# A change to a kernel

A Trainium2 kernel in raw Bass. Each change is traced through the code before it is run; then its result is given, and at the end why.

## The inputs

The reference program's inputs, by name, type and shape:

~~~text
x: float32 [16, 256, 256]
ctx_1024: float32 [16, 120, 256]
mask_BxSxS2_ik1: int32 [16, 256, 120]
L0_xattn_Wq: float32 [256, 256]
L0_xattn_Wkv: float32 [256, 512]
L0_ffn_W1: float32 [8, 256, 1024]
L0_ffn_b1: float32 [8, 1024]
L0_ffn_W2: float32 [8, 1024, 256]
L0_ffn_b2: float32 [8, 256]
L0_ffn_gate_W: float32 [256, 8]
L0_ffn_shared_W: float32 [256, 256]
L0_ffn_shared_b: float32 [256]
L0_ffn_gamma: float32 [256]
L0_ffn_beta: float32 [256]
L1_xattn_Wq: float32 [256, 256]
L1_xattn_Wk: float32 [256, 256]
L1_xattn_Wv: float32 [256, 256]
L1_ffn_weight: float32 [256, 256]
L1_ffn_bias: float32 [256]
~~~

## The kernel

This version passes the check below. Parts that the changes do not touch are left out, as marked.

~~~python
from contextlib import ExitStack
import numpy as np
import concourse.bass as bass
from concourse import mybir
from concourse.bass import IndirectOffsetOnAxis
F32 = mybir.dt.float32
BF16 = mybir.dt.bfloat16
I32 = mybir.dt.int32
U32 = mybir.dt.uint32
ALU = mybir.AluOpType
ACT = mybir.ActivationFunctionType
AX = mybir.AxisListType
P = 128
B, S, D = 16, 256, 256
TOK = B * S
TILES = TOK // P
KC = D // P
CTX = 120
# ... lines 19 to 21 left out
E, HID = 8, 1024
HB = HID // P
SLOT_TILES = 2 * TILES + E - 1
ROWS_Y = 2 * TOK
EPS = 1e-5
MASKED = -1.0e9
# ... lines 28 to 37 left out
def ge(eng, sem, value):
    if isinstance(value, int) and value <= 0:
        return
    eng.wait_ge(sem, value)
def ge_alone(eng, sem, value, met):
    if isinstance(value, int):
        ge(eng, sem, value)
        return
    eng.lower_val(value)
    eng.wait_ge(*met)
    eng.wait_ge(sem, value)
# ... lines 49 to 51 left out
        if debug is not None and name in debug:
            return debug[name]
        return nc.dram_tensor(name, shape, dt).ap()
    x2_d = scratch("x2_rows", (TOK, D))
    xn2_d = scratch("xn2_rows", (TOK, D))
    sh_d = scratch("shared_rows", (TOK, D))
# ... lines 58 to 60 left out
        def sb(name, shape, dt=F32, stack=outer):
            return stack.enter_context(nc.sbuf_tensor(name, shape, dt))
        def sem(name):
            return outer.enter_context(nc.semaphore(name))
        ident = sb("ident", [P, P])
        eps_c = sb("eps_c", [P, 1])
        weights12 = sb("weights12", [P, TILES, 2])
# ... lines 68 to 89 left out
def attention_phase(nc, sem, ident, eps_c, shared, logits, w1_sb, s_w1, x, ctx, wq0, wkv0,
                    w1, gate_w, shared_w, shared_b, x2_d, xn2_d):
    st = ExitStack()
    with st:
        def sb(name, shape, dt=F32):
            return st.enter_context(nc.sbuf_tensor(name, shape, dt))
        def ps(name, shape, dt=F32):
            return st.enter_context(nc.psum_tensor(name, shape, dt))
        SG = D + E
        wq = sb("a_wq", [P, KC, D])
# ... lines 100 to 106 left out
        xnT = sb("a_xnT", [P, KC, S])
        ctx_t = sb("a_ctx", [P, D])
        ctxT = sb("a_ctxT", [P, KC, CTX])
        qT = sb("a_qT", [P, KC, S])
        kT = sb("a_kT", [P, KC, CTX])
# ... lines 112 to 119 left out
        x2 = [sb(f"a_x2_{u}", [P, D]) for u in range(2)]
# ... lines 121 to 134 left out
        xnT_ps = S_ps[0][:, 0, :].rearrange("p (k n) -> p k n", k=KC)
        v_ps = S_ps[0][0:CTX, 0, 0:D]
        k_ps = S_ps[0][:, 0, 0:KC * CTX].rearrange("p (k n) -> p k n", k=KC)
        ctxT_ps = S_ps[0][:, 1, 0:KC * CTX].rearrange("p (k n) -> p k n", k=KC)
        q_ps = S_ps[0][:, 1, :].rearrange("p (k n) -> p k n", k=KC)
        s_wq, s_wkv, s_wsg, s_sbb = (sem(f"a_{n}_loaded") for n in ("wq", "wkv", "wsg", "sb"))
# ... lines 141 to 143 left out
        s_ctx = sem("a_ctx_loaded")
# ... lines 145 to 151 left out
        s_xnT_p = sem("a_xnT_psum")
        s_xnT = sem("a_xnT_ready")
        s_ctxT_p = sem("a_ctxT_psum")
        s_ctxT = sem("a_ctxT_ready")
        s_k_p = sem("a_k_psum")
        s_k = sem("a_k_ready")
        s_kbd = sem("a_kbd_ready")
        s_q_p = sem("a_q_psum")
        s_q = sem("a_q_ready")
# ... lines 161 to 173 left out
        s_x2 = sem("a_x2_ready")
# ... lines 175 to 188 left out
        def batches(eng, body):
            body(0)
            body(1)
            with eng.Fori(2, B - 2) as b:
                body(b)
            body(B - 2)
            body(B - 1)
        def exists(n, limit=TILES):
            return not isinstance(n, int) or 0 <= n < limit
        with nc.Block() as block:
# ... lines 199 to 309 left out
                def body(b):
                    if exists(b + 1, B):
                        ln1(b + 1)
                    if exists(2 * b - 1):
                        ln2(2 * b - 1)
                    if exists(b + 1, B):
                        key_blocks(b + 1)
                    ln2(2 * b)
# ... lines 318 to 320 left out
            def _(pe):
# ... lines 322 to 334 left out
                def project(b):
# ... lines 336 to 356 left out
                def scores(u, h):
                    for r in range(2):
                        rows = slice(64 * r, 64 * r + 64)
                        i = pe.matmul(S_ps[h][:, r, 0:4 * CTX], qT[rows, h, u * P:(u + 1) * P],
                                      kbd[rows, h].rearrange("p j c -> p (j c)"),
                                      start=True, stop=True)
                    i.then_inc(s_S, 1)
                def turn_probs(t, q):
                    pe.wait_ge(s_exp, 2 * t + q // 2 + 1)
                    ge(pe, s_T, 4 * t + q - 1)
                    for j in range(4):
                        i = pe.transpose(T_ps[q % 2][0:CTX, j * P:(j + 1) * P],
                                         pr[q // 2][:, 4 * (q % 2) + j, :], ident[:])
                    i.then_inc(s_T_p, 1)
                def weigh(t, q):
                    pe.wait_ge(s_T, 4 * t + q + 1)
                    for j in range(4):
                        i = pe.matmul(O_ps[VB * j:VB * (j + 1), q * P:(q + 1) * P],
                                      vaug[0:CTX, 4 * q + j, :], pT[q % 2][0:CTX, j, :],
                                      start=True, stop=True, skip_group_check=True)
                    i.then_inc(s_pv, 1)
# ... lines 378 to 450 left out
            def _(dve):
# ... lines 452 to 485 left out
                def combine(t, u):
# ... lines 487 to 534 left out
            def _(act):
# ... lines 536 to 549 left out
                def keep_inputs(b):
                    act.wait_ge(s_xnT_p, b + 1)
                    act.copy(xnT[:], xnT_ps).then_inc(s_xnT, 1)
                    act.wait_ge(s_ctxT_p, b + 1)
                    act.copy(ctxT[:], ctxT_ps).then_inc(s_ctxT, 1)
                def keep_projected(b):
                    act.wait_ge(s_k_p, b + 1)
                    ge(act, s_kbd, b)
                    act.copy(kT[:], k_ps).then_inc(s_k, 1)
                    act.wait_ge(s_q_p, b + 1)
                    act.copy(qT[:], q_ps).then_inc(s_q, 1)
# ... lines 561 to 574 left out
                def keep_oT(t):
                    act.wait_ge(s_pv, 4 * t + 4)
                    ge(act, s_ob, t)
                    act.copy(oT[:].rearrange("p q n -> p (q n)"), O_ps[:, :]).then_inc(s_oT, 1)
# ... lines 579 to 618 left out
def routing_phase(nc, sem, w2_sb, w2, s_w2, shared, logits, weights12, gather_idx,
                  scatter_idx, tile_expert, sh_d):
    st = ExitStack()
    with st:
        def sb(name, shape, dt=F32):
            return st.enter_context(nc.sbuf_tensor(name, shape, dt))
        def ps(name, shape, dt=F32):
            return st.enter_context(nc.psum_tensor(name, shape, dt))
        TE = TILES * E
        NS = SLOT_TILES
# ... lines 629 to 650 left out
        nt = [sb(f"r_ntiles{i}", [P, E]) for i in range(5)]
# ... lines 652 to 669 left out
        s_g = sem("r_shared_gelu")
        s_sh = sem("r_shared_stored")
# ... lines 672 to 680 left out
        with nc.Block() as block:
# ... lines 682 to 701 left out
            def _(dve):
# ... lines 703 to 711 left out
                dve.tensor_tensor(pb[:], lg, over_e(mx[:]), ALU.subtract).then_inc(s_shift, 1)
# ... lines 713 to 739 left out
                src = 0
                n = 1
                while n < TILES:
# ... lines 743 to 745 left out
                    src = 1 - src
# ... lines 747 to 803 left out
            def _(act):
# ... lines 805 to 809 left out
                for n in range(2):
                    act.activation(shared[:, n * half:(n + 1) * half],
                                   shared[:, n * half:(n + 1) * half], ACT.Gelu).then_inc(s_g, 1)
# ... lines 813 to 835 left out
            def _(sp):
                half = TILES // 2
                for n in range(2):
                    sp.wait_ge(s_g, n + 1)
                    sp.dma_start(sh_d[n * half * P:(n + 1) * half * P, :]
                                 .rearrange("(t p) d -> p t d", p=P),
                                 shared[:, n * half * D:(n + 1) * half * D]
                                 .rearrange("p (t d) -> p t d", d=D)).then_inc(s_sh, 16)
                sp.wait_ge(s_sh, 32)
def expert_phase(nc, sem, ident, w1_sb, w2_sb, b1_bc, b2_bc, s_w1, s_w2, s_b12, b1, b2,
                 gather_idx, scatter_idx, tile_expert, xn2_d, y_d):
    st = ExitStack()
    with st:
        def sb(name, shape, dt=F32):
            return st.enter_context(nc.sbuf_tensor(name, shape, dt))
        def ps(name, shape, dt=F32):
            return st.enter_context(nc.psum_tensor(name, shape, dt))
        NS = SLOT_TILES
# ... lines 854 to 875 left out
        s_hT = sem("b_hiddenT_ready")
        s_y_p = sem("b_y_psum")
# ... lines 878 to 886 stand in the diff
            @block.sync
            def _(sp):
# ... lines 889 to 893 left out
            def _(pool):
                def gather(n, i):
                    ge_alone(pool, s_xT_p, n - 1, (s_b12, 32))
                    ge(pool, s_x[i], 8 * (n - i))
                    pool.tensor_copy(gi[i][:], gather_idx[:, bass.ds(n, 1)]).then_inc(s_gi, 1)
# ... lines 899 to 901 left out
                def scatter(n, i):
                    ge_alone(pool, s_y_st[i], 8 * (n - i), (s_b12, 32))
                    pool.tensor_copy(si[i][:], scatter_idx[:, bass.ds(n, 1)]).then_inc(s_si, 1)
# ... lines 905 to 911 left out
                def body(n, i, first, last):
                    if not (isinstance(n, int) and n >= NS - 2):
                        gather(n + 2, i)
                    if not first:
                        scatter(n - 1, 1 - i)
                    if last:
                        scatter(n, i)
                tiles(pool, body)
                pool.wait_ge(s_y_st[0], 16 * ((NS + 1) // 2))
                pool.wait_ge(s_y_st[1], 16 * (NS // 2))
            @block.tensor
            def _(pe):
                def turn_rows(n, i):
                    pe.wait_ge(s_x[i], 8 * (n - i) + 16)
                    ge(pe, s_xT, n)
                    for k in range(KC):
                        j = pe.transpose(x_ps[:, k * P:(k + 1) * P], xg[i][:, k * P:(k + 1) * P],
                                         ident[:])
                    j.then_inc(s_xT_p, 1)
# ... lines 931 to 977 left out
            def _(dve):
# ... lines 979 to 989 left out
                def finish(n, i, e):
                    dve.wait_ge(s_y_p, n + 1)
                    ge(dve, s_y_st[i], 8 * (n - i))
                    dve.tensor_tensor(y[i][:], y_ps[:], b2_bc[:, bass.ds(e * D, D)], ALU.add
                                      ).then_inc(s_y, 1)
# ... lines 995 to 1001 left out
                def body(n, i, first, last):
                    keep_hiddenT(n, 0)
                    keep_hiddenT(n, 1)
                    if not last:
                        e = expert_of(n + 1)
                        bias_hidden(n + 1, 0, e)
                        bias_hidden(n + 1, 1, e)
                    finish(n, i, expert_of(n))
                tiles(dve, body)
            @block.scalar
            def _(act):
# ... lines 1013 to 1016 left out
                def keep_rowsT(n):
                    act.wait_ge(s_xT_p, n + 1)
                    ge(act, s_h_p, 2 * n)
                    act.copy(xT[:], x_ps[:]).then_inc(s_xT, 1)
# ... lines 1021 to 1024 left out
                def body(n, i, first, last):
                    if not last:
                        gelu(n + 1, 0)
                        gelu(n + 1, 1)
                        if not (isinstance(n, int) and n == NS - 2):
                            keep_rowsT(n + 2)
                tiles(act, body)
def second_phase(nc, sem, ident, eps_c, weights12, x2_d, sh_d, y_d, ctx, mask, gamma, beta,
                 wq1, wk1, wv1, ffn_w, ffn_b, out):
    st = ExitStack()
    with st:
        def sb(name, shape, dt=F32):
            return st.enter_context(nc.sbuf_tensor(name, shape, dt))
        def ps(name, shape, dt=F32):
            return st.enter_context(nc.psum_tensor(name, shape, dt))
        T2 = [P, 2, D]
# ... lines 1041 to 1068 stand in the diff
        nmax = sb("c_nmax", [P, 2])
        pr = sb("c_probs", [P, 2, CTX])
        psum_ = sb("c_prob_sum", [P, 2])
        rs = sb("c_rs", [P, 2])
        pT = sb("c_probsT", [P, 2, P])
        x4 = [sb(f"c_x4_{i}", T2) for i in range(2)]
        xn4 = sb("c_xn4", T2)
# ... lines 1076 to 1078 left out
        vq = sb("c_vq", T2)
        ex = sb("c_exp", T2)
        mg = sb("c_magic", T2)
        sq = sb("c_shifted", T2)
        rq = sb("c_rounded", T2)
        xd = sb("c_xd", T2)
        xdT = sb("c_xdT", [P, 2, KC, P])
        x4b = sb("c_x4b", T2)
        o = sb("c_out", T2)
        ln = {}
# ... lines 1089 to 1104 stand in the diff
        o_ps = ps("c_o_ps", T2)
        xdT_ps = ps("c_xdT_ps", [P, 2, KC, P])
        f_ps = ps("c_f_ps", T2)
# ... lines 1108 to 1118 stand in the diff
        s_acc = sem("c_experts_summed")
        s_gm = sem("c_gamma_applied")
        s_x2b = sem("c_x2_beta")
        s_x3 = sem("c_x3_ready")
        s_xnT_p = sem("c_xnT_psum")
# ... lines 1124 to 1137 stand in the diff
        s_mx = sem("c_max_ready")
        s_e = sem("c_probs_ready")
        s_pT_p = sem("c_probsT_psum")
# ... lines 1141 to 1143 left out
        s_x4 = sem("c_x4_ready")
# ... lines 1145 to 1147 left out
        s_vq = sem("c_vq_ready")
# ... lines 1149 to 1156 left out
        s_x4b = sem("c_x4_bias")
        s_o = sem("c_out_ready")
# ... lines 1159 to 1171 stand in the diff
            dve.wait_ge(s_am, n + 1)
            ge(dve, s_xd, n)
            dve.tensor_scalar(sc[:], am[:], 1.0 / QMAX, TINY, ALU.mult, ALU.max
# ... lines 1175 to 1179 left out
        def per_block(a):
            return a[:].unsqueeze(2).broadcast_to([P, 2 * NB, BLK])
        def to_blocks(pool, src, n):
            pool.wait_ge(s_rsc, n + 1)
            ge(pool, s_sq, n)
            pool.tensor_tensor(blocks(vq), src, per_block(rsc), ALU.mult).then_inc(s_vq, 1)
        def magic(dve, n):
            dve.wait_ge(s_vq, n + 1)
            dve.tensor_scalar(ex[:].bitcast(U32), vq[:].bitcast(U32), 0x7F800000, None,
                              ALU.bitwise_and).then_inc(s_ex, 1)
            dve.wait_ge(s_ex, n + 1)
            dve.tensor_scalar(mg[:], ex[:], 1.0, ROUND3, ALU.max, ALU.mult).then_inc(s_mg, 1)
        def round_blocks(dve, dst, n):
            dve.wait_ge(s_mg, n + 1)
            dve.scalar_tensor_tensor(out=sq[:], in0=vq[:], scalar=TIE, in1=mg[:], op0=ALU.add,
                                     op1=ALU.add).then_inc(s_sq, 1)
            dve.wait_ge(s_sq, n + 1)
            dve.tensor_tensor(rq[:], sq[:], mg[:], ALU.subtract).then_inc(s_rq, 1)
            dve.wait_ge(s_rq, n + 1)
            ge(dve, s_xdT_p, n)
            dve.tensor_tensor(blocks(dst), blocks(rq), per_block(sc), ALU.mult).then_inc(s_xd, 1)
# ... lines 1201 to 1348 stand in the diff
                    dve.scalar_tensor_tensor(out=z[:], in0=z_ps, scalar=float(D) ** -0.5,
                                             in1=keep[:], op0=ALU.mult, op1=ALU.mult
                                             ).then_inc(s_z1, 1)
                    dve.wait_ge(s_z1, n + 1)
                    dve.tensor_tensor(z[:], z[:], bias[:], ALU.add).then_inc(s_z2, 1)
                    dve.wait_ge(s_z2, n + 1)
                    dve.tensor_reduce(nmax[:], z[:], AX.X, ALU.max, negate=True).then_inc(s_mx, 1)
                def attended(n, i):
                    dve.wait_ge(s_e, n + 1)
                    dve.reciprocal(rs[:], psum_[:]).then_inc(s_rs, 1)
# ... lines 1359 to 1364 stand in the diff
                                                     op0=ALU.mult, op1=ALU.add)
                    a.then_inc(s_x4, 1)
                    dve.wait_ge(s_x4, n + 1)
                    stats(dve, Q, x4[i], n)
                def finish(n):
                    dve.wait_ge(s_f_p, n + 1)
                    dve.wait_ge(s_x4b, n + 1)
                    ge(dve, s_ost, 16 * n)
                    dve.tensor_tensor(o[:], x4b[:], f_ps[:], ALU.add).then_inc(s_o, 1)
                dve.wait_ge(s_fw, 16)
                quantise_scales(dve, fw[:], 0)
# ... lines 1376 to 1421 stand in the diff
                    ge(act, s_rs, n)
                    for u in range(2):
                        a = act.activation(pr[:, u, :], z[:, u, :], ACT.Exp, bias=nmax[:, u:u + 1],
                                           accum_out=psum_[:, u:u + 1])
                    a.then_inc(s_e, 1)
                def keep_probsT(n):
                    act.wait_ge(s_pT_p, n + 1)
                    ge(act, s_o_p, n)
                    act.copy(pT[0:CTX], pT_ps).then_inc(s_pT, 1)
                def keep_xdT(n):
                    act.wait_ge(s_xdT_p, n + 2)
# ... lines 1433 to 1463 stand in the diff
            def _(pe):
                def turn_quantised(src, n):
                    pe.wait_ge(s_xd, n + 1)
                    if isinstance(n, int) and n == 1:
                        pe.wait_ge(s_wdT, 1)
                    elif not isinstance(n, int) or n > 1:
                        pe.wait_ge(s_xdT, n - 1)
                    for u in range(2):
                        for k in range(KC):
                            j = pe.transpose(xdT_ps[:, u, k, :], src[:, u, k * P:(k + 1) * P],
                                             ident[:])
                    j.then_inc(s_xdT_p, 1)
                def linear(n):
                    pe.wait_ge(s_xdT, n + 1)
                    ge(pe, s_o, n)
                    for u in range(2):
                        for k in range(KC):
# ... lines 1481 to 1493 stand in the diff
                        for u in range(2):
                            j = pe.transpose(xnT_ps[:, k, u * P:(u + 1) * P],
# ... lines 1496 to 1535 stand in the diff
                    for u in range(2):
# ... lines 1537 to 1552 stand in the diff
_INS = ["x", "ctx_1024", "mask_BxSxS2_ik1", "L0_xattn_Wq", "L0_xattn_Wkv", "L0_ffn_W1",
        "L0_ffn_b1", "L0_ffn_W2", "L0_ffn_b2", "L0_ffn_gate_W", "L0_ffn_shared_W",
        "L0_ffn_shared_b", "L0_ffn_gamma", "L0_ffn_beta", "L1_xattn_Wq", "L1_xattn_Wk",
        "L1_xattn_Wv", "L1_ffn_weight", "L1_ffn_bias"]
def kernel(**inputs):
# ... lines 1558 to 1561 left out
    for name in _INS:
        a = np.ascontiguousarray(inputs[name])
# ... lines 1564 to 1570 left out
~~~

## The check

Each version is built for the chip and then run in the instruction-level simulator with its race detector on. The run must end, and the outputs must be finite and agree with the reference within bounds. A version can fail by a data race, a semaphore race, a deadlock, NaN or inf, wrong values, a read of memory that it has not written, or a refusal by the build. The simulator fills memory that was never written with NaN and refuses most reads of bytes that still belong to an earlier tile. The race detector takes semaphore waits and drains, with what follows from them, as order. Queue order serves between TensorE's matmuls and transposes, except in the row-tile case below; on another engine it does not order a compute instruction's write after an earlier compute instruction's read, whatever the distance. It also counts as data races, when nothing orders them, two engines on one PSUM bank and 32-partition quadrant, reads included; two matmuls from different row tiles of one tiling mode into one bank and quadrant; and two Pool instructions in which different Q7 cores both read or both write the same 16 partitions, the cores being counted from each operand's start partition. A wait on an engine's compute instruction covers its earlier compute instructions. Most reads of SBUF or PSUM bytes last written under another tensor's name are refused, padding included.

## Change 1, to the kernel above

~~~diff
--- before.py
+++ after.py
@@ -878,9 +878,11 @@
         s_y = sem("b_y_ready")
         def tiles(eng, body):
             body(0, 0, True, False)
-            with eng.Fori(0, (NS - 3) // 2) as g:
-                body(2 * g + 1, 1, False, False)
-                body(2 * g + 2, 0, False, False)
+            body(1, 1, False, False)
+            body(2, 0, False, False)
+            with eng.Fori(0, (NS - 5) // 2) as g:
+                body(2 * g + 3, 1, False, False)
+                body(2 * g + 4, 0, False, False)
             body(NS - 2, 1, False, False)
             body(NS - 1, 0, False, True)
         with nc.Block() as block:
@@ -1041,28 +1043,29 @@
         wq = sb("c_wq", [P, KC, D])
         wk = sb("c_wk", [P, KC, D])
         wv = sb("c_wv", [P, KC, D])
+        wqT = sb("c_wqT", [P, KC, D])
+        wkT = sb("c_wkT", [P, KC, D])
+        wkq = sb("c_wkq", [P, KC, D])
         fw = sb("c_fw", T2)
         fwd = sb("c_fwd", T2)
         wdT = sb("c_wdT", [P, KC, D])
         gam = sb("c_gamma", [P, D])
         bet = sb("c_beta", [P, D])
         fb = sb("c_fb", [P, D])
-        yk = sb("c_yk", [P, 2, 2, D])
-        sh = sb("c_sh", T2)
-        x2 = sb("c_x2", T2)
-        w12 = sb("c_w12", [P, 2, 2])
+        yk = [sb(f"c_yk{i}", [P, 2, 2, D]) for i in range(2)]
+        sh = [sb(f"c_sh{i}", T2) for i in range(2)]
+        x2 = [sb(f"c_x2_{i}", T2) for i in range(2)]
+        w12 = [sb(f"c_w12_{i}", [P, 2, 2]) for i in range(2)]
         acc = sb("c_acc", T2)
         nrm = sb("c_nrm", T2)
         x3 = [sb(f"c_x3_{i}", T2) for i in range(2)]
         xn3 = sb("c_xn3", T2)
-        ctx_t = sb("c_ctx", [P, D])
+        ctx_t = [sb(f"c_ctx{i}", [P, D]) for i in range(2)]
         ctxT = sb("c_ctxT", [P, KC, CTX])
-        kT = sb("c_kT", [P, KC, CTX])
+        gT = sb("c_gT", [P, KC, CTX])
         vv = sb("c_v", [P, D])
         xnT = sb("c_xnT", [P, KC, S])
-        qT = sb("c_qT", [P, KC, S])
-        mk = sb("c_mask", [P, 2, CTX], I32)
-        off = sb("c_off", [P, 2, CTX])
+        mk = [sb(f"c_mask{i}", [P, 2, CTX], I32) for i in range(2)]
         keep = sb("c_keep", [P, 2, CTX])
         bias = sb("c_bias", [P, 2, CTX])
         z = sb("c_z", [P, 2, CTX])
@@ -1089,16 +1092,17 @@
         for n in ("l", "m", "q"):
             ln[n] = dict(bn=sb(f"c_{n}bn", [P, 2, 6]), mv=sb(f"c_{n}mv", [P, 2, 2]),
                          y=sb(f"c_{n}y", [P, 2]), nt=sb(f"c_{n}nt", [P, 2, 2]),
-                         s_bn=sem(f"c_{n}_bn"), s_st=sem(f"c_{n}_stats"), s_ln=sem(f"c_{n}_log"),
+                         nb=sb(f"c_{n}nb", [P, 2]),
+                         s_st=sem(f"c_{n}_stats"),
                          s_y=sem(f"c_{n}_guess"), s_nt=sem(f"c_{n}_newton"),
                          s_n=sem(f"c_{n}_normalised"))
         L, M, Q = ln["l"], ln["m"], ln["q"]
         xnT_ps = ps("c_xnT_ps", [P, KC, S])
-        q_ps = ps("c_q_ps", [P, KC, S])
+        w_ps = ps("c_w_ps", [P, KC, D])
         kv_ps = ps("c_kv_ps", [P, 512])
         ctxT_ps = kv_ps[:, 0:KC * CTX].rearrange("p (k c) -> p k c", k=KC)
         v_ps = kv_ps[0:CTX, D:2 * D]
-        k_ps = ps("c_k_ps", [P, KC, CTX])
+        g_ps = ps("c_g_ps", [P, KC, CTX])
         zp_ps = ps("c_zp_ps", [P, 512])
         z_ps = zp_ps[:, 0:2 * CTX].rearrange("p (u c) -> p u c", u=2)
         pT_ps = zp_ps[0:CTX, 256:512].rearrange("p (u n) -> p u n", u=2)
@@ -1108,11 +1112,11 @@
         s_w = sem("c_attention_weights")
         s_fw = sem("c_ffn_weight")
         s_vec = sem("c_vectors")
-        s_yk = sem("c_yk_loaded")
-        s_sh = sem("c_sh_loaded")
-        s_x2 = sem("c_x2_loaded")
-        s_ctx = sem("c_ctx_loaded")
-        s_mk = sem("c_mask_loaded")
+        s_yk = [sem(f"c_yk{i}_loaded") for i in range(2)]
+        s_sh = [sem(f"c_sh{i}_loaded") for i in range(2)]
+        s_x2 = [sem(f"c_x2{i}_loaded") for i in range(2)]
+        s_ctx = [sem(f"c_ctx{i}_loaded") for i in range(2)]
+        s_mk = [sem(f"c_mask{i}_loaded") for i in range(2)]
         s_w12 = sem("c_w12_ready")
         s_a1 = sem("c_first_choice_scaled")
         s_a2 = sem("c_second_choice_added")
@@ -1124,14 +1128,16 @@
         s_xnT = sem("c_xnT_ready")
         s_ctxT_p = sem("c_ctxT_psum")
         s_ctxT = sem("c_ctxT_ready")
-        s_k_p = sem("c_k_psum")
-        s_k = sem("c_k_ready")
+        s_g_p = sem("c_g_psum")
+        s_g = sem("c_g_ready")
         s_v_p = sem("c_v_psum")
         s_v = sem("c_v_ready")
-        s_q_p = sem("c_q_psum")
-        s_q = sem("c_q_ready")
-        s_off = sem("c_mask_off")
-        s_mb = sem("c_mask_ready")
+        s_wT_p = sem("c_weightsT_psum")
+        s_wT = sem("c_weightsT_ready")
+        s_kq_p = sem("c_wkq_psum")
+        s_kq = sem("c_wkq_ready")
+        s_keep = sem("c_mask_keep")
+        s_mb = sem("c_mask_bias")
         s_z_p = sem("c_z_psum")
         s_z1 = sem("c_z_kept")
         s_z2 = sem("c_z_masked")
@@ -1159,13 +1165,15 @@
         s_ost = sem("c_out_stored")
         s_wdT = sem("c_wdT_ready")
         def batches(eng, body):
-            body(0, True, False, False, 0)
-            body(1, True, True, False, 1)
-            with eng.Fori(0, (B - 2) // 2) as g:
-                body(2 * g + 2, True, True, True, 0)
-                body(2 * g + 3, True, True, True, 1)
-            body(B, False, True, True, 0)
-            body(B + 1, False, False, True, 1)
+            for n in range(4):
+                body(n, n % 2)
+            with eng.Fori(0, (B - 6) // 2) as g:
+                body(2 * g + 4, 0)
+                body(2 * g + 5, 1)
+            for n in range(B - 2, B + 3):
+                body(n, n % 2)
+        def exists(n):
+            return not isinstance(n, int) or 0 <= n < B
         def quantise_scales(dve, src, n):
             dve.tensor_reduce(am[:], src.rearrange("p u (g c) -> p (u g) c", c=BLK), AX.X,
                               ALU.max, apply_absolute_value=True).then_inc(s_am, 1)
@@ -1201,148 +1209,151 @@
         def stats(dve, g, src, n):
             for u in range(2):
                 i = dve.bn_stats(g["bn"][:, u, :], src[:, u, :])
-            i.then_inc(g["s_bn"], 1)
-            ge_alone(dve, g["s_bn"], n + 1, (s_vec, 48))
+            i.then_inc(g["s_st"], 1)
+            ge_alone(dve, g["s_st"], 2 * n + 1, (s_vec, 48))
             for u in range(2):
                 i = dve.bn_aggr(g["mv"][:, u, :], g["bn"][:, u, :])
             i.then_inc(g["s_st"], 1)
         def guess(act, g, n):
-            act.wait_ge(g["s_st"], n + 1)
+            act.wait_ge(g["s_st"], 2 * n + 2)
             act.activation(g["y"][:], g["mv"][:, :, 1], ACT.Ln, bias=eps_c[:]
-                           ).then_inc(g["s_ln"], 1)
-            act.wait_ge(g["s_ln"], n + 1)
+                           ).then_inc(g["s_y"], 1)
+            act.wait_ge(g["s_y"], 2 * n + 1)
             act.activation(g["y"][:], g["y"][:], ACT.Exp, scale=-0.5).then_inc(g["s_y"], 1)
         def newton(pool, g, n):
             a, c = g["nt"][:, :, 0], g["nt"][:, :, 1]
             ge(pool, g["s_n"], n)
-            pool.wait_ge(g["s_y"], n + 1)
+            pool.wait_ge(g["s_y"], 2 * n + 2)
             pool.tensor_tensor(a, g["y"][:], g["y"][:], ALU.mult)
+            pool.tensor_scalar(g["nb"][:], g["mv"][:, :, 0], -1.0, None, ALU.mult)
             pool.tensor_scalar(c, g["mv"][:, :, 1], EPS, -0.5, ALU.add, ALU.mult
                                ).then_inc(g["s_nt"], 1)
-            pool.wait_ge(g["s_nt"], 4 * n + 1)
+            pool.wait_ge(g["s_nt"], 5 * n + 1)
             pool.tensor_tensor(a, a, c, ALU.mult).then_inc(g["s_nt"], 1)
-            ge_alone(pool, g["s_nt"], 4 * n + 2, (s_vec, 48))
+            ge_alone(pool, g["s_nt"], 5 * n + 2, (s_vec, 48))
             pool.tensor_scalar(a, a, 1.5, None, ALU.add).then_inc(g["s_nt"], 1)
-            pool.wait_ge(g["s_nt"], 4 * n + 3)
+            pool.wait_ge(g["s_nt"], 5 * n + 3)
             pool.tensor_tensor(a, a, g["y"][:], ALU.mult).then_inc(g["s_nt"], 1)
-        def normalise(dve, g, dst, src, n):
-            dve.wait_ge(g["s_nt"], 4 * n + 4)
+            pool.wait_ge(g["s_nt"], 5 * n + 4)
+            pool.tensor_tensor(g["nb"][:], a, g["nb"][:], ALU.mult).then_inc(g["s_nt"], 1)
+        def normalise(act, g, dst, src, n):
+            act.wait_ge(g["s_nt"], 5 * n + 5)
             for u in range(2):
-                i = dve.tensor_scalar(dst[:, u, :], src[:, u, :], g["mv"][:, u, 0:1],
-                                      g["nt"][:, u, 0:1], ALU.subtract, ALU.mult)
+                i = act.activation(dst[:, u, :], src[:, u, :], ACT.Identity,
+                                   bias=g["nb"][:, u:u + 1], scale=g["nt"][:, u, 0:1])
             i.then_inc(g["s_n"], 1)
         with nc.Block() as block:
             @block.sync
             def _(sp):
-                def rows(a, b, tail="p u d"):
+                def rows(a, b):
                     return a[bass.ds(b * S, S), :].rearrange("(u p) d -> p u d", p=P)
-                def load(n):
-                    ge(sp, s_a2, n)
-                    sp.dma_start(yk[:].rearrange("p u k d -> p u (k d)"),
+                def load(n, i):
+                    ge(sp, s_a2, n - 1)
+                    sp.dma_start(yk[i][:].rearrange("p u k d -> p u (k d)"),
                                  y_d.rearrange("(t k) d -> t (k d)", k=2)[bass.ds(n * S, S), :]
-                                 .rearrange("(u p) d -> p u d", p=P)).then_inc(s_yk, 16)
-                    ge(sp, s_acc, n)
-                    sp.dma_start(sh[:], rows(sh_d, n)).then_inc(s_sh, 16)
-                    ge(sp, s_x3, n)
-                    sp.dma_start(x2[:], rows(x2_d, n)).then_inc(s_x2, 16)
-                def load_attention(n):
-                    ge(sp, s_ctxT_p, n)
-                    sp.dma_start(ctx_t[0:CTX, :], ctx[bass.ds(n, 1)].rearrange("o p d -> (o p) d")
-                                 ).then_inc(s_ctx, 16)
-                    ge(sp, s_off, n)
-                    sp.dma_start(mk[:], mask[bass.ds(n, 1)]
-                                 .rearrange("o (u p) c -> p (o u) c", p=P)).then_inc(s_mk, 16)
-                def store(n):
-                    sp.wait_ge(s_o, n + 1)
-                    sp.dma_start(rows(out, n), o[:]).then_inc(s_ost, 16)
-                load(0)
+                                 .rearrange("(u p) d -> p u d", p=P)).then_inc(s_yk[i], 16)
+                    ge(sp, s_acc, n - 1)
+                    sp.dma_start(sh[i][:], rows(sh_d, n)).then_inc(s_sh[i], 16)
+                    ge(sp, s_x3, n - 1)
+                    sp.dma_start(x2[i][:], rows(x2_d, n)).then_inc(s_x2[i], 16)
+                def load_attention(n, i):
+                    ge(sp, s_ctxT_p, n - 1)
+                    sp.dma_start(ctx_t[i][0:CTX, :], ctx[bass.ds(n, 1)]
+                                 .rearrange("o p d -> (o p) d")).then_inc(s_ctx[i], 16)
+                    ge(sp, s_keep, n - 1)
+                    sp.dma_start(mk[i][:], mask[bass.ds(n, 1)]
+                                 .rearrange("o (u p) c -> p (o u) c", p=P)).then_inc(s_mk[i], 16)
+                load(0, 0)
                 sp.dma_start(fw[:], ffn_w.rearrange("(u p) d -> p u d", p=P)).then_inc(s_fw, 16)
                 for dst, src in ((gam, gamma), (bet, beta), (fb, ffn_b)):
                     sp.dma_start(dst[:], src.partition_broadcast(P)).then_inc(s_vec, 16)
-                load_attention(0)
-                for dst, src in ((wk, wk1), (wv, wv1), (wq, wq1)):
+                load_attention(0, 0)
+                for dst, src in ((wk, wk1), (wq, wq1), (wv, wv1)):
                     sp.dma_start(dst[:], src.rearrange("(k p) n -> p k n", p=P)).then_inc(s_w, 16)
-                def body(n, one, two, three, i):
-                    if one and not (isinstance(n, int) and n == B - 1):
-                        if isinstance(n, int):
-                            load(n + 1)
-                            load_attention(n + 1)
-                        else:
-                            load(n + 1)
-                            load_attention(n + 1)
-                    if three:
-                        store(n - 2)
-                body(0, True, False, False, 0)
-                body(1, True, True, False, 1)
-                with sp.Fori(2, B - 1) as n:
-                    body(n, True, True, True, 0)
-                store(B - 3)
-                store(B - 2)
-                store(B - 1)
+                def body(n, i):
+                    if exists(n + 1):
+                        load(n + 1, 1 - i)
+                        load_attention(n + 1, 1 - i)
+                    if exists(n - 3):
+                        sp.wait_ge(s_o, n - 2)
+                        sp.dma_start(rows(out, n - 3), o[:]).then_inc(s_ost, 16)
+                batches(sp, body)
                 sp.wait_ge(s_ost, 16 * B)
             @block.gpsimd
             def _(pool):
-                def stage_one(n, i):
-                    ge(pool, s_acc, n)
-                    pool.tensor_copy(w12[:], weights12[:, bass.ds(2 * n, 2), :]
+                def keep_weights(n, i):
+                    ge(pool, s_a2, n - 1)
+                    pool.tensor_copy(w12[i][:], weights12[:, bass.ds(2 * n, 2), :]
                                      ).then_inc(s_w12, 1)
-                def stage_one_norm(n, i):
-                    newton(pool, L, n)
-                    pool.wait_ge(s_x2, 16 * n + 16)
+                def add_beta(n, i):
+                    pool.wait_ge(s_x2[i], 8 * (n - i) + 16)
                     if isinstance(n, int) and n == 0:
                         pool.wait_ge(s_vec, 48)
-                    pool.tensor_tensor(x2[:], x2[:], bet[:].unsqueeze(1).broadcast_to(T2), ALU.add
+                    pool.tensor_tensor(x2[i][:], x2[i][:],
+                                       bet[:].unsqueeze(1).broadcast_to(T2), ALU.add
                                        ).then_inc(s_x2b, 1)
+                def times_gamma(n):
+                    pool.wait_ge(L["s_n"], n + 1)
+                    pool.tensor_tensor(nrm[:], nrm[:], gam[:].unsqueeze(1).broadcast_to(T2),
+                                       ALU.mult).then_inc(s_gm, 1)
+                def mask_bias(n):
+                    ge_alone(pool, s_keep, n + 1, (s_vec, 48))
+                    ge(pool, s_z2, n)
+                    pool.tensor_scalar(bias[:], keep[:], -MASKED, MASKED, ALU.mult, ALU.add
+                                       ).then_inc(s_mb, 1)
+                def add_bias(n, i):
+                    pool.wait_ge(s_x4, n + 1)
+                    ge(pool, s_o, n)
+                    pool.tensor_tensor(x4b[:], x4[i][:], fb[:].unsqueeze(1).broadcast_to(T2),
+                                       ALU.add).then_inc(s_x4b, 1)
+                keep_weights(0, 0)
                 to_blocks(pool, blocks(fw), 0)
-                def body(n, one, two, three, i):
-                    if one:
-                        stage_one(n, i)
-                    if three:
+                def body(n, i):
+                    if exists(n + 1):
+                        keep_weights(n + 1, 1 - i)
+                    if exists(n - 1):
+                        mask_bias(n - 1)
+                    if exists(n - 2):
+                        add_bias(n - 2, i)
+                    if exists(n):
+                        add_beta(n, i)
+                    if exists(n - 2):
                         to_blocks(pool, blocks(xn4), n - 1)
-                    if one:
-                        stage_one_norm(n, i)
-                    if three:
-                        ge(pool, s_o, n - 2)
-                        pool.tensor_tensor(x4b[:], x4[i][:], fb[:].unsqueeze(1).broadcast_to(T2),
-                                           ALU.add).then_inc(s_x4b, 1)
-                    if one:
+                    if exists(n):
+                        newton(pool, L, n)
+                        times_gamma(n)
                         newton(pool, M, n)
-                    if two:
+                    if exists(n - 1):
                         newton(pool, Q, n - 1)
                 batches(pool, body)
             @block.vector
             def _(dve):
-                def combine(n):
+                def combine(n, i):
                     dve.wait_ge(s_a1, n + 1)
                     for u in range(2):
-                        a = dve.scalar_tensor_tensor(out=acc[:, u, :], in0=yk[:, u, 1, :],
-                                                     scalar=w12[:, u, 1:2], in1=acc[:, u, :],
+                        a = dve.scalar_tensor_tensor(out=acc[:, u, :], in0=yk[i][:, u, 1, :],
+                                                     scalar=w12[i][:, u, 1:2], in1=acc[:, u, :],
                                                      op0=ALU.mult, op1=ALU.add)
                     a.then_inc(s_a2, 1)
                     dve.wait_ge(s_a2, n + 1)
-                    dve.wait_ge(s_sh, 16 * n + 16)
-                    dve.scalar_tensor_tensor(out=acc[:], in0=sh[:], scalar=0.5, in1=acc[:],
+                    dve.wait_ge(s_sh[i], 8 * (n - i) + 16)
+                    dve.scalar_tensor_tensor(out=acc[:], in0=sh[i][:], scalar=0.5, in1=acc[:],
                                              op0=ALU.mult, op1=ALU.add).then_inc(s_acc, 1)
                     dve.wait_ge(s_acc, n + 1)
                     stats(dve, L, acc, n)
                 def residual(n, i):
-                    normalise(dve, L, nrm, acc, n)
-                    dve.wait_ge(L["s_n"], n + 1)
-                    dve.tensor_tensor(nrm[:], nrm[:], gam[:].unsqueeze(1).broadcast_to(T2),
-                                      ALU.mult).then_inc(s_gm, 1)
                     dve.wait_ge(s_gm, n + 1)
                     dve.wait_ge(s_x2b, n + 1)
                     ge(dve, M["s_n"], n - 1)
-                    dve.tensor_tensor(x3[i][:], nrm[:], x2[:], ALU.add).then_inc(s_x3, 1)
+                    dve.tensor_tensor(x3[i][:], nrm[:], x2[i][:], ALU.add).then_inc(s_x3, 1)
                     dve.wait_ge(s_x3, n + 1)
                     stats(dve, M, x3[i], n)
-                def mask_terms(n):
-                    dve.wait_ge(s_mk, 16 * n + 16)
-                    dve.tensor_scalar(off[:], mk[:], 0.0, None, ALU.is_equal).then_inc(s_off, 1)
+                def mark(n, i):
+                    dve.wait_ge(s_mk[i], 8 * (n - i) + 16)
+                    ge(dve, s_mb, n)
+                    dve.tensor_scalar(keep[:], mk[i][:], 0.0, None, ALU.not_equal
+                                      ).then_inc(s_keep, 1)
                 def masked(n):
-                    dve.wait_ge(s_off, n + 1)
-                    dve.tensor_scalar(keep[:], off[:], -1.0, 1.0, ALU.mult, ALU.add)
-                    dve.tensor_scalar(bias[:], off[:], MASKED, None, ALU.mult).then_inc(s_mb, 1)
                     dve.wait_ge(s_z_p, n + 1)
                     dve.wait_ge(s_mb, n + 1)
                     ge(dve, s_e, n)
@@ -1359,6 +1370,7 @@
                     dve.wait_ge(s_rs, n + 1)
                     dve.wait_ge(s_o_p, n + 1)
                     ge(dve, s_x4b, n - 1)
+                    ge(dve, Q["s_n"], n)
                     for u in range(2):
                         a = dve.scalar_tensor_tensor(out=x4[i][:, u, :], in0=o_ps[:, u, :],
                                                      scalar=rs[:, u:u + 1], in1=x3[i][:, u, :],
@@ -1376,46 +1388,50 @@
                 magic(dve, 0)
                 round_blocks(dve, fwd, 0)
                 dve.wait_ge(s_vec, 48)
-                def body(n, one, two, three, i):
-                    if one:
-                        combine(n)
-                    if three:
-                        ge(dve, s_vq, n - 1)
-                        normalise(dve, Q, xn4, x4[i], n - 2)
+                def body(n, i):
+                    if exists(n):
+                        combine(n, i)
+                    if exists(n - 3):
+                        finish(n - 3)
+                    if exists(n - 2):
                         dve.wait_ge(Q["s_n"], n - 1)
                         quantise_scales(dve, xn4[:], n - 1)
-                    if two:
-                        mask_terms(n - 1)
+                    if exists(n - 1):
                         masked(n - 1)
-                    if one:
+                    if exists(n - 2):
+                        magic(dve, n - 1)
+                        round_blocks(dve, xd, n - 1)
+                    if exists(n):
                         residual(n, i)
-                    if three:
-                        magic(dve, n - 1)
-                    if three:
-                        round_blocks(dve, xd, n - 1)
-                    if two:
+                    if exists(n - 1):
                         attended(n - 1, 1 - i)
-                    if one:
-                        ge(dve, s_xnT_p, n)
-                        normalise(dve, M, xn3, x3[i], n)
-                    if three:
-                        finish(n - 2)
+                    if exists(n):
+                        mark(n, i)
                 batches(dve, body)
             @block.scalar
             def _(act):
-                def keep_inputs(n):
+                def scale_first(n, i):
+                    act.wait_ge(s_w12, n + 1)
+                    act.wait_ge(s_yk[i], 8 * (n - i) + 16)
+                    ge(act, L["s_n"], n)
+                    for u in range(2):
+                        a = act.mul(acc[:, u, :], yk[i][:, u, 0, :], w12[i][:, u, 0:1])
+                    a.then_inc(s_a1, 1)
+                def keep_xnT(n):
+                    act.wait_ge(s_xnT_p, n + 1)
+                    ge(act, s_z_p, n)
+                    act.copy(xnT[:], xnT_ps[:]).then_inc(s_xnT, 1)
+                def keep_context(n):
                     act.wait_ge(s_ctxT_p, n + 1)
                     ge(act, s_v_p, n)
                     act.copy(ctxT[:], ctxT_ps).then_inc(s_ctxT, 1)
-                    act.wait_ge(s_xnT_p, n + 1)
-                    act.copy(xnT[:], xnT_ps[:]).then_inc(s_xnT, 1)
-                    act.wait_ge(s_k_p, n + 1)
-                    act.copy(kT[:], k_ps[:]).then_inc(s_k, 1)
+                def keep_projected(n):
+                    act.wait_ge(s_g_p, n + 1)
+                    ge(act, s_z_p, n)
+                    act.copy(gT[:], g_ps[:]).then_inc(s_g, 1)
                     act.wait_ge(s_v_p, n + 1)
                     ge(act, s_o_p, n)
                     act.copy(vv[0:CTX, :], v_ps).then_inc(s_v, 1)
-                    act.wait_ge(s_q_p, n + 1)
-                    act.copy(qT[:], q_ps[:]).then_inc(s_q, 1)
                 def exps(n):
                     act.wait_ge(s_mx, n + 1)
                     ge(act, s_pT_p, n)
@@ -1433,31 +1449,44 @@
                     ge(act, s_f_p, n)
                     act.copy(xdT[:], xdT_ps[:]).then_inc(s_xdT, 1)
                 load_exp_and_log(nc, act)
+                act.wait_ge(s_wT_p, 1)
+                act.copy(wkT[:], xnT_ps[:]).then_inc(s_wT, 1)
+                act.wait_ge(s_wT_p, 2)
+                act.copy(wqT[:], w_ps[:]).then_inc(s_wT, 1)
+                act.wait_ge(s_kq_p, 1)
+                act.copy(wkq[:], o_ps[:]).then_inc(s_kq, 1)
+                scale_first(0, 0)
                 act.wait_ge(s_xdT_p, 1)
                 act.copy(wdT[:].rearrange("p k (u n) -> p u k n", u=2), xdT_ps[:]
                          ).then_inc(s_wdT, 1)
-                def scale_first(n):
-                    act.wait_ge(s_w12, n + 1)
-                    act.wait_ge(s_yk, 16 * n + 16)
-                    ge(act, L["s_n"], n)
-                    for u in range(2):
-                        a = act.mul(acc[:, u, :], yk[:, u, 0, :], w12[:, u, 0:1])
-                    a.then_inc(s_a1, 1)
-                def body(n, one, two, three, i):
-                    if one:
-                        scale_first(n)
-                    if two:
-                        keep_inputs(n - 1)
-                    if one:
+                def body(n, i):
+                    if exists(n) and not (isinstance(n, int) and n == 0):
+                        scale_first(n, i)
+                    if exists(n - 1):
+                        ge(act, s_xnT_p, n - 1)
+                        normalise(act, M, xn3, x3[1 - i], n - 1)
+                    if exists(n - 2):
+                        ge(act, s_vq, n - 1)
+                        normalise(act, Q, xn4, x4[i], n - 2)
+                    if exists(n - 1):
+                        keep_xnT(n - 1)
+                    if exists(n):
                         guess(act, L, n)
-                    if two:
+                        keep_context(n)
+                    if exists(n - 1):
                         exps(n - 1)
+                    if exists(n):
+                        ge(act, s_x3, n)
+                        normalise(act, L, nrm, acc, n)
+                    if exists(n - 1):
                         keep_probsT(n - 1)
-                    if one:
+                    if exists(n):
+                        keep_projected(n)
+                    if exists(n - 2):
+                        keep_xdT(n - 2)
+                    if exists(n):
                         guess(act, M, n)
-                    if three:
-                        keep_xdT(n - 2)
-                    if two:
+                    if exists(n - 1):
                         guess(act, Q, n - 1)
                 batches(act, body)
             @block.tensor
@@ -1481,13 +1510,27 @@
                             j = pe.matmul(f_ps[:, u, :], xdT[:, u, k, :], wdT[:, k, :],
                                           start=(k == 0), stop=(k == KC - 1))
                     j.then_inc(s_f_p, 1)
-                def inputs(n):
-                    pe.wait_ge(s_ctx, 16 * n + 16)
+                def turn_weights(dst, src):
+                    for m in range(KC):
+                        for k in range(KC):
+                            j = pe.transpose(dst[:, m, k * P:(k + 1) * P],
+                                             src[:, k, m * P:(m + 1) * P], ident[:])
+                    j.then_inc(s_wT_p, 1)
+                def weights_product():
+                    pe.wait_ge(s_wT, 2)
+                    for k in range(KC):
+                        for m in range(KC):
+                            j = pe.matmul(o_ps[:, k, :], wkT[:, m, k * P:(k + 1) * P],
+                                          wqT[:, m, :], start=(m == 0), stop=(m == KC - 1))
+                    j.then_inc(s_kq_p, 1)
+                def turn_context(n, i):
+                    pe.wait_ge(s_ctx[i], 8 * (n - i) + 16)
                     ge(pe, s_ctxT, n)
                     for k in range(KC):
-                        j = pe.transpose(ctxT_ps[:, k, :], ctx_t[0:CTX, k * P:(k + 1) * P],
+                        j = pe.transpose(ctxT_ps[:, k, :], ctx_t[i][0:CTX, k * P:(k + 1) * P],
                                          ident[0:CTX, 0:CTX])
                     j.then_inc(s_ctxT_p, 1)
+                def turn_rows(n):
                     pe.wait_ge(M["s_n"], n + 1)
                     ge(pe, s_xnT, n)
                     for k in range(KC):
@@ -1496,40 +1539,36 @@
                                              xn3[:, u, k * P:(k + 1) * P], ident[:])
                     j.then_inc(s_xnT_p, 1)
                 def project(n):
+                    if isinstance(n, int) and n == 0:
+                        pe.wait_ge(s_kq, 1)
                     pe.wait_ge(s_ctxT, n + 1)
-                    ge(pe, s_k, n)
+                    ge(pe, s_g, n)
                     for m in range(KC):
                         for k in range(KC):
-                            j = pe.matmul(k_ps[:, m, :], wk[:, k, m * P:(m + 1) * P],
+                            j = pe.matmul(g_ps[:, m, :], wkq[:, k, m * P:(m + 1) * P],
                                           ctxT[:, k, :], start=(k == 0), stop=(k == KC - 1))
-                    j.then_inc(s_k_p, 1)
+                    j.then_inc(s_g_p, 1)
                     ge(pe, s_v, n)
                     for k in range(KC):
                         j = pe.matmul(v_ps, ctxT[:, k, :], wv[:, k, :],
                                       start=(k == 0), stop=(k == KC - 1))
                     j.then_inc(s_v_p, 1)
+                def scores(n):
+                    pe.wait_ge(s_g, n + 1)
                     pe.wait_ge(s_xnT, n + 1)
-                    ge(pe, s_q, n)
-                    for m in range(KC):
-                        for k in range(KC):
-                            j = pe.matmul(q_ps[:, m, :], wq[:, k, m * P:(m + 1) * P],
-                                          xnT[:, k, :], start=(k == 0), stop=(k == KC - 1))
-                    j.then_inc(s_q_p, 1)
-                def scores(n):
-                    pe.wait_ge(s_q, n + 1)
-                    pe.wait_ge(s_k, n + 1)
                     ge(pe, s_z1, n)
                     for u in range(2):
                         for k in range(KC):
-                            j = pe.matmul(z_ps[:, u, :], qT[:, k, u * P:(u + 1) * P], kT[:, k, :],
+                            j = pe.matmul(z_ps[:, u, :], xnT[:, k, u * P:(u + 1) * P], gT[:, k, :],
                                           start=(k == 0), stop=(k == KC - 1))
                     j.then_inc(s_z_p, 1)
-                def attend(n):
+                def turn_probs(n):
                     pe.wait_ge(s_e, n + 1)
                     ge(pe, s_pT, n)
                     for u in range(2):
                         j = pe.transpose(pT_ps[:, u, :], pr[:, u, :], ident[:])
                     j.then_inc(s_pT_p, 1)
+                def weigh(n):
                     pe.wait_ge(s_pT, n + 1)
                     pe.wait_ge(s_v, n + 1)
                     ge(pe, s_x4, n)
@@ -1537,16 +1576,25 @@
                         j = pe.matmul(o_ps[:, u, :], pT[0:CTX, u, :], vv[0:CTX, :],
                                       start=True, stop=True)
                     j.then_inc(s_o_p, 1)
+                pe.wait_ge(s_w, 48)
+                turn_weights(xnT_ps, wk)
+                turn_weights(w_ps, wq)
+                weights_product()
                 turn_quantised(fwd, 0)
-                def body(n, one, two, three, i):
-                    if isinstance(n, int) and n == 1:
-                        pe.wait_ge(s_w, 48)
-                    if two:
-                        inputs(n - 1)
-                        project(n - 1)
+                def body(n, i):
+                    if exists(n - 1):
+                        turn_rows(n - 1)
+                    if exists(n):
+                        turn_context(n, i)
+                    if exists(n - 1):
                         scores(n - 1)
-                        attend(n - 1)
-                    if three:
+                    if exists(n):
+                        project(n)
+                    if exists(n - 1):
+                        turn_probs(n - 1)
+                    if exists(n - 1):
+                        weigh(n - 1)
+                    if exists(n - 2):
                         turn_quantised(xd, n - 1)
                         linear(n - 2)
                 batches(pe, body)
~~~

### Trace

1. Hunks in order.
- `tiles` in the expert phase: trips 1 and 2 are peeled, and the loop count becomes `(NS - 5) // 2`.
- Second-phase SBUF: adds `wqT`, `wkT`, `wkq`; doubles `yk`, `sh`, `x2`, `w12`, `ctx_t`, `mk`; `kT` becomes `gT`; `qT` and `off` go.
- Norm groups gain `nb` and lose `s_bn` and `s_ln`.
- PSUM: `q_ps` becomes `w_ps`, `k_ps` becomes `g_ps`.
- Semaphores: load semaphores are split by parity; `s_g*`, `s_wT*`, `s_kq*` and `s_keep` are added.
- `batches` runs bodies 0..B+2, with `exists` as the guard.
- `stats`, `guess`, `newton` have new counts; `normalise` moves to ScalarE.
- SP, Pool, DVE, ACT and PE bodies are reordered. Pool takes the gamma multiply and mask bias. PE forms a weight product once.

2. Trip counts. NS = 2*32+7 = 71. The peeled trips are 0, 1, 2; the loop has 33 rounds covering 3..68; then 69 and 70 run. All 71 run once with unchanged parity. In `batches`, 0..3, then 5 rounds covering 4..13, then 14..18. At n=18 only `exists(n - 3)`=15 holds, so `finish(15)` and its store run. Nothing is dropped.

3. Does the product give the old scores? `turn_weights` puts src block (k, m) at dst block (m, k), so `wkT[j,d]` and `wqT[j,e]` result. `o_ps[:, k, :]` sums `wkT[:, m, k*P..]` against `wqT[:, m, :]`, giving wkq[d,e] = sum_j wk[d,j] wq[e,j]. `project` makes g[e,c] = sum_d wkq[d,e] ctx[d,c], and `scores` contracts e with `xnT`. That equals q·k up to fp32 rounding. Every accumulation group closes before the next start in its bank.

4. Setup banks. `weights_product` waits `s_wT` 2, so ACT has left `xnT_ps` and `w_ps`. `pe.wait_ge(s_kq, 1)` in `project(0)` precedes `weigh(0)` into `o_ps`. `s_w` 48 is the total of its three loads, so no partial sum can satisfy it.

5. Normalisation counts. `stats` posts 2n+1 and 2n+2; `guess` waits 2n+2 and posts two on `s_y`; `newton` waits 2n+2. Its five increments come from c, a*c, a+1.5, a*y and nb*a. The initial a and negated mean precede the c increment, so the wait at 5n+1 covers them. `normalise` at 5n+5 computes x*r + (-mean*r), which is right. `ge(pool, g["s_n"], n)` protects the old nt and nb.

6. Can `bn_stats` or `bn_aggr` overwrite bn or mv while an earlier round reads them? L: `combine(n)` waits `s_a1`, after ACT's `ge(act, L["s_n"], n)`. Q: `ge(dve, Q["s_n"], n)` in `attended`. M: `residual` waits only for `M["s_n"]` n-1, one round short. However, DVE runs `masked(n-1)` first and waits `s_z_p` n; PE's scores need `s_xnT` n, whose copy needs `turn_rows(n-1)`, which waits `M["s_n"]` n. The M round n-1 is therefore complete.

7. Load slots. `s_yk[0]` for n=0, 2, 4 is awaited at 16, 32, 48; `s_yk[1]` for n=1, 3 at 16, 32. `load(n)` waits `s_a2`, `s_acc` and `s_x3` at n-1, meaning item n-2 has finished with that parity. Those consumers had awaited the old DMA, so two increments of 16 never mix. `ctx_t` uses `s_ctxT_p` n-1 and `mk` uses `s_keep` n-1 likewise. `keep_weights(n+1)` waits `s_a2` n, which covers both readers of item n-1.

8. Bank `kv_ps` holds `ctxT_ps` and `v_ps`. `turn_context(n)` now comes before `weigh(n-1)` with its `s_v` wait. Can it meet ACT reading `v_ps` for n-1? PE first runs `turn_rows(n-1)` with `pe.wait_ge(M["s_n"], n)`. That increment is issued in ACT body n, after `keep_projected(n-1)` in body n-1, and a wait covers earlier ACT instructions. The overlap is closed. In the other direction, `project(n)` waits `s_ctxT` n+1 before writing `v_ps`.

9. Bank `zp_ps`: `turn_probs(n)` waits `s_e`, which follows `s_mx` and DVE's read of z. `scores(n+1)` follows `weigh(n)`, which waited `s_pT`. `g_ps`, `xdT_ps` and `f_ps` have their own guards.

10. SBUF overwrites. `keep`: `mark(n)` waits `s_mb` n, and DVE waited `s_z1` in `masked(n-1)`. `bias`: Pool waits `s_z2` n. `nrm`: ACT waits `s_x3` n. `x3[i]`: `M["s_n"]` n-1 covers ACT's read, and the `s_x4` wait in `attended(n-2)` covers DVE's. `gT` and `xnT`: `s_z_p` n. `ctxT`: `s_v_p` n. `xn4`: `s_vq` n-1. `x4`: `s_x4b` and `Q["s_n"]`.
Mask arithmetic gives 1e9-1e9 = 0 when kept and -1e9 otherwise.

11. Deadlock, body n in a middle trip. ACT's M and Q normalisations need Pool work from body n-1. `guess(L)` needs `combine(n)`, whose `s_a1` is already posted. `exps(n-1)` needs `masked(n-1)`: bias from `mark(n-1)` in DVE body n-1, `s_g` n from ACT body n-1. `finish(n-3)` needs `linear(n-3)` from PE body n-1 and bias from Pool body n-1. Pool then reaches `newton(L)`; ACT normalises, Pool multiplies gamma and DVE runs `residual`. PE's `weigh(n-1)` needs `keep_probsT`, ahead of ACT's `guess(M)`. `keep_xdT` needs `round_blocks`, earlier on DVE. SP body n-1 issues load n before its store. No cycle.

12. First and last trips. Pool's `add_beta(0)` waits `s_vec` 48 before gamma is read. `turn_quantised(xd, 1)` waits `s_wdT`. At n=17, Q normalise 15, quantise 16 and linear 15 all run.

13. Operands. Pool touches only SBUF; ACT takes [P,1] bias and scale in fp32; PSUM keeps eight tensors. SBUF growth is about 13 KiB on roughly 80, but outer tensors are partly left out. Semaphores rise by one net; the total cannot be formed.

14. Weighing. No fault is found. The riskiest new access is `turn_context(n)` beside ACT's read of `v_ps`, closed by `pe.wait_ge(M["s_n"], n + 1)` in `turn_rows`. Next is mv of M, closed by `s_z_p`. The remaining doubt is unseen space and semaphore totals. The forecast is a pass.

Verdict before the run: it passes the check (chance of passing: 77 in 100).

### Result

The version passed the check.

## Why change 1 passed

A near version was refused by the build:

~~~text
AssertionError: tensor_tensor on nc.gpsimd: not_equal with in0 dt.int32, in1 dt.int32 and out dt.float32 has no Pool-engine datapath: with a floating-point out the Pool engine runs only pow, or add, subtract and mult on floating-point inputs (neuron-cc: NCC_IBIR766 "the Pool engine only supports pow/add/subtract/mult for float TensorTensor", or NCC_IXCG966 / NCC_IXCG083 when in0 is a 32- or 64-bit integer); use nc.vector.tensor_tensor
  line 1334, in _: batches(pool, body)
  line 1171, in batches: body(n, n % 2)
  line 1330, in body: mask_terms(n, i)
  line 1304, in mask_terms: pool.tensor_tensor(keep[:], mk[i][:], zero_i[:], ALU.not_equal
~~~

From that version to this one:

~~~diff
--- before.py
+++ after.py
@@ -1067,5 +1067,4 @@
         xnT = sb("c_xnT", [P, KC, S])
         mk = [sb(f"c_mask{i}", [P, 2, CTX], I32) for i in range(2)]
-        zero_i = sb("c_zeros", [P, 2, CTX], I32)
         keep = sb("c_keep", [P, 2, CTX])
         bias = sb("c_bias", [P, 2, CTX])
@@ -1138,5 +1137,4 @@
         s_kq_p = sem("c_wkq_psum")
         s_kq = sem("c_wkq_ready")
-        s_zero = sem("c_zeros_set")
         s_keep = sem("c_mask_keep")
         s_mb = sem("c_mask_bias")
@@ -1299,10 +1297,7 @@
                     pool.tensor_tensor(nrm[:], nrm[:], gam[:].unsqueeze(1).broadcast_to(T2),
                                        ALU.mult).then_inc(s_gm, 1)
-                def mask_terms(n, i):
-                    pool.wait_ge(s_mk[i], 8 * (n - i) + 16)
+                def mask_bias(n):
+                    ge_alone(pool, s_keep, n + 1, (s_vec, 48))
                     ge(pool, s_z2, n)
-                    pool.tensor_tensor(keep[:], mk[i][:], zero_i[:], ALU.not_equal
-                                       ).then_inc(s_keep, 1)
-                    ge_alone(pool, s_keep, n + 1, (s_vec, 48))
                     pool.tensor_scalar(bias[:], keep[:], -MASKED, MASKED, ALU.mult, ALU.add
                                        ).then_inc(s_mb, 1)
@@ -1313,10 +1308,10 @@
                                        ALU.add).then_inc(s_x4b, 1)
                 keep_weights(0, 0)
-                pool.memset(zero_i[:], 0).then_inc(s_zero, 1)
                 to_blocks(pool, blocks(fw), 0)
-                pool.wait_ge(s_zero, 1)
                 def body(n, i):
                     if exists(n + 1):
                         keep_weights(n + 1, 1 - i)
+                    if exists(n - 1):
+                        mask_bias(n - 1)
                     if exists(n - 2):
                         add_bias(n - 2, i)
@@ -1328,5 +1323,4 @@
                         newton(pool, L, n)
                         times_gamma(n)
-                        mask_terms(n, i)
                         newton(pool, M, n)
                     if exists(n - 1):
@@ -1355,4 +1349,9 @@
                     dve.wait_ge(s_x3, n + 1)
                     stats(dve, M, x3[i], n)
+                def mark(n, i):
+                    dve.wait_ge(s_mk[i], 8 * (n - i) + 16)
+                    ge(dve, s_mb, n)
+                    dve.tensor_scalar(keep[:], mk[i][:], 0.0, None, ALU.not_equal
+                                      ).then_inc(s_keep, 1)
                 def masked(n):
                     dve.wait_ge(s_z_p, n + 1)
@@ -1407,4 +1406,6 @@
                     if exists(n - 1):
                         attended(n - 1, 1 - i)
+                    if exists(n):
+                        mark(n, i)
                 batches(dve, body)
             @block.scalar
~~~

The easy place to break was the mask comparison when mask work moved partly to Pool. Its input `mk[i]` is int32, its output `keep` is float32. The near version ran `pool.tensor_tensor(keep[:], mk[i][:], zero_i[:], ALU.not_equal`. The build refused it. By the message, with a floating-point output `tensor_tensor` on Pool runs only pow, or add, subtract and mult on floating-point inputs.

This version makes the comparison on VectorE: `dve.tensor_scalar(keep[:], mk[i][:], 0.0, None, ALU.not_equal`. Pool keeps only the mult and add on float32 `keep`. The rule comes from the message. The skill pages list no such limit, though the VectorE page says integer operands are converted to fp32.

The split adds a handoff, and the printed waits close it. `mask_bias` waits `s_keep` n+1 before reading `keep`. `mark(n)` waits `ge(dve, s_mb, n)` before overwriting it, and `masked(n-1)` on the same queue has already waited `s_z1`. `bias` is held by `ge(pool, s_z2, n)`. `mark(n-1)` ends DVE body n-1, so `mask_bias(n-1)` in Pool body n has its input without a cycle. The mask slot reload waits `s_keep` n-1, after item n-2 was read.

On a chip. No chip run of this version is shown, and a pass in the simulator leaves that open.

The trace in hindsight. The forecast was right. Steps 6 to 11 decided it. They close the reuse of `mv`, the load slots, the `kv_ps` and `zp_ps` banks, the mask buffers, and the order between queues. Recounted: 71 expert trips, batch bodies 0 to 18, eight PSUM tensors, 13352 bytes of SBUF growth and one net semaphore all agree.

Step 13 tested Pool for memory only and never examined operation and dtype, the ground on which the near version was refused. Its "roughly 80" KiB was an estimate with tensors left out. The pass settles its open doubt about space and semaphore totals.

To carry over. When elementwise work moves between VectorE and Pool, check the operation together with each input and output dtype against what that engine runs, here an int32 comparison with a float32 output. Then check the waits in both directions on the buffer handed over.
